# A change to a kernel

A Trainium2 kernel in raw Bass. Each change is traced through the code before it is run; then its result is given, and at the end why.

## The inputs

From the reference program:

~~~python
kernel_name = 'mk_decoder_postln_d1_seqx_r4_0a7646'
~~~

The reference program's inputs, by name, type and shape:

~~~text
x: float32 [2, 512, 256]
ctx_768: float32 [2, 1024, 192]
mask_BxS_bk0: bool [2, 512]
L0_attn_Wq: float32 [256, 256]
L0_attn_bq: float32 [256]
L0_attn_Wk: float32 [256, 256]
L0_attn_bk: float32 [256]
L0_attn_Wv: float32 [256, 256]
L0_attn_bv: float32 [256]
L0_attn_Wo: float32 [256, 256]
L0_attn_bo: float32 [256]
L0_xattn_Wq: float32 [256, 256]
L0_xattn_Wkv: float32 [512, 192]
L0_ffn_W_r: float32 [256, 256]
L0_ffn_W_k: float32 [256, 256]
L0_ffn_W_v: float32 [256, 256]
L0_ffn_mu_r: float32 [256]
L0_ffn_mu_k: float32 [256]
~~~

## The kernel

This version passes the check below. Parts that the changes do not touch are left out, as marked.

~~~python
from contextlib import ExitStack
import concourse.bass as bass
from concourse import mybir
F32 = mybir.dt.float32
BF16 = mybir.dt.bfloat16
I32 = mybir.dt.int32
U8 = mybir.dt.uint8
ALU = mybir.AluOpType
ACT = mybir.ActivationFunctionType
AX = mybir.AxisListType.X
P = 128
B, S, D = 2, 512, 256
H, HD = 16, 16
S2, DC = 1024, 192
CC = D // P
XC = 96
QT = S // P
KB = S // P
XKB = S2 // P
HG = 4
UNITS = H // HG
PAIRS = H // 2
VW = HD + 1
EPS = 1e-5
QSCALE = float(HD) ** -0.5
Q_PARTS = (0, 0, 0, 1, 1, 2)
K_PARTS = (2, 0, 1, 0, 1, 0)
SPLIT_ROWS = HD * len(Q_PARTS)
MAX_ROW = SPLIT_ROWS
MAX_ROWS = 2 * HG
CROSS_ROWS = SPLIT_ROWS + MAX_ROWS
SELF_ROWS = CROSS_ROWS + 3
PRING = 6
SELF_A = B * PAIRS
CROSS_A = B * UNITS
SELF_U = B * UNITS
LAST = QT - 1
def plan():
    at_step = list(range(SELF_A + UNITS)) + [None, None] + list(range(SELF_A + UNITS, SELF_A + CROSS_A))
    when = {a: s for s, a in enumerate(at_step) if a is not None}
    last_step = max(when.values()) + 3
    def proj(w, b, halves=1):
        return [("proj", w, b, dc, half) for dc in range(CC) for half in range(halves)]
    def two(kind, b):
        return [(kind, b, n) for n in range(2)]
    order = [("proj", "q", 0, 0, 0), ("proj", "k", 0, 0, 0)]
    xval = [[("xval", b, n) for n in range(XKB // 2)] for b in range(B)]
    split = (proj("q", 0) + proj("k", 0))[1::2] + proj("q", 1) + proj("k", 1) + proj("x", 0, 2) + proj("x", 1, 2)
    split[3], split[4] = split[4], split[3]
    beside = two("val", 0) + [None] + xval[0] + [("ctxsum", 0), ("mean", 0)] + two("val", 1) + [("ctxsum", 1)]
    early = {0: [split[0], beside[0], split[1]], 1: [split[2], beside[1]], 2: [split[3], beside[3]],
             3: [split[4], beside[4]], 4: [split[5], beside[5]], 5: [split[6], beside[6]],
             6: [split[7], ("ctxsum", 0), ("mean", 0)], 7: [split[8], ("val", 1, 0)], 8: [split[9], ("val", 1, 1)],
             9: [("ctxsum", 1), ("bias", 0), split[10]], 10: [split[11], ("bias", 1)], 11: [split[12]], 12: [split[13]]}
    first = when[SELF_A - 1] + 3
    placed = {
        first - 7: {1: two("attnT", 0), 5: two("wo", 0)},
        first - 6: {1: [("lnA", 1, 0)], 5: [("lnB", 1, 0)]},
        first - 5: {1: two("x1T", 0), 5: proj("c", 0), 7: [("qxread", 0)]},
        first - 4: {1: [("fill", 0)]},
        first + 1: {0: two("attnT", 1), 2: [xval[1][0]], 3: two("wo", 1), 5: [("lnA", 1, 1)], 6: [xval[1][1]]},
        first + 2: {0: [("lnB", 1, 1), xval[1][2]], 1: two("x1T", 1), 2: [xval[1][3]], 4: proj("c", 1),
                    5: [("qxread", 1)], 6: [("mean", 1)]},
        first + 3: {1: [("fill", 1)]},
        first + 4: {6: [("select", 0), ("rare", 0)], 7: [("lnA", 2, 0)]},
        first + 5: {2: [("lnB", 2, 0)], 4: two("x2T", 0), 5: [("mixA", 0)], 7: [("mixB", 0)]},
        first + 6: {1: two("fk", 0), 4: two("fr", 0), 7: [("fv", 0, 0)]},
        first + 7: {1: [("fv", 0, 1)], 2: [("lnA", 3, 0)], 6: [("lnB", 3, 0)]},
    }
    for s in range(last_step + 1):
        todo = early.get(s, [])
        for i in range(8):
            if s < len(at_step) and at_step[s] is not None:
                order.append(("A", at_step[s], i))
            a = next((a for a in when if when[a] == s - 2), None)
            if a is not None:
                order.append(("B", a, i))
            m = next((a for a in when if when[a] == s - 1), None)
            if i == 3 and m is not None:
                order.append(("M", m))
            if i in (1, 4, 6) and todo:
                order.append(todo.pop(0))
            order += placed.get(s, {}).get(i, [])
            if s >= 4 and s % 2 == 0 and (s - 4) // 2 < SELF_U and 2 <= i < 2 + KB:
                u = (s - 4) // 2
                order.append(("C", u, i - 2))
                if i == 1 + KB:
                    order += [("O", u)]
            if s >= 4 and s % 2 == 0 and (s - 4) // 2 < SELF_U and i == 6:
                order.append(("norm", (s - 4) // 2))
                if s == PAIRS + 2:
                    order.append(("kxread", 0))
            c = next((a for a in when if when[a] == s - 3 and a >= SELF_A), None)
            if c is not None:
                u = SELF_U + c - SELF_A
                if i < 4:
                    order += [("C", u, 2 * i), ("C", u, 2 * i + 1)]
                if i == 3:
                    order.append(("O", u))
                if i == 5:
                    order.append(("norm", u))
        if s == when[SELF_A - 1] + 2:
            order.append(("kxread", 1))
    b = B - 1
    order += [("select", b), ("rare", b), ("lnA", 2, b), ("lnB", 2, b)] + two("x2T", b) + [("mixA", b), ("mixB", b)]
    order += two("fk", b) + two("fr", b) + two("fv", b) + [("lnA", 3, b), ("lnB", 3, b)]
    return order
def decoder_layer(nc, x, xT, ctxT, mask, wqk, cols, wv, bv, wo, bo, xwqT, xwkvT, wrT, wkT, wvT, k_rows, q_rows, ident,
                  out):
    order = plan()
    items = [e for e in order if e[0] in ("proj", "val", "xval", "mean", "norm", "attnT", "wo", "x1T", "x2T", "fk",
                                          "fr", "fv")]
    nth = {e: n for n, e in enumerate(items)}
    ON_ACT = ("xval", "mean", "attnT", "x1T", "x2T", "fk", "fr")
    rank = {}
    for e in items:
        rank[e] = sum(1 for f in items[:nth[e] + 1] if (f[0] in ON_ACT) == (e[0] in ON_ACT))
    splits = [e for e in items if e[0] == "proj"]
    split_no = {e: k for k, e in enumerate(splits)}
    ln_no = {e[1:]: n + 1 for n, e in enumerate(e for e in order if e[0] == "lnA")}
    def fast(e):
        return e[1] == "c" or e in splits[:2]
    split_rank = {e: sum(1 for f in splits[:split_no[e] + 1] if fast(f) == fast(e)) for e in splits}
    ctx = ExitStack()
    with ctx:
        def sb(name, shape, dt=F32):
            return ctx.enter_context(nc.sbuf_tensor(name, shape, dt))
        def ps(name, shape, dt=F32):
            return ctx.enter_context(nc.psum_tensor(name, shape, dt))
        def sem(name):
            return ctx.enter_context(nc.semaphore(name))
        ops = [sb(f"ops{b}", [P, 2, H, S], BF16) for b in range(B)]
        kx = [ops[b][:, :, :, :].rearrange("p a h t -> p (a h t)").rearrange("p (h t) -> p h t", h=H) for b in range(B)]
        probs = sb("probs", [P, PRING * KB * S])
        pself = probs[:, :].rearrange("p (r k t) -> p r k t", r=PRING, k=KB)
        pcross = probs[:, :].rearrange("p (u j k t) -> p u j k t", u=3, j=HG, k=XKB)
        RARE = 2
        v_self = sb("v_self", [P, B * KB * H * VW])
        vs = v_self[:, :].rearrange("p (b k h d) -> p b k h d", b=B, k=KB, h=H)
        v_cross = sb("v_cross", [P, B, XKB, H, VW])
        x_sb = sb("x_sb", [P, B, QT, D])
        xT_sb = sb("xT_sb", [P, B, CC, S])
        ctx_sb = sb("ctx_sb", [P, 2, S2])
        attn = sb("attn", [P, B, QT, D])
        w_qk = sb("w_qk", [P, CC, 2 * D])
        w_v, w_o, w_xq = (sb(f"w{n}", [P, CC, D]) for n in ("v", "o", "xq"))
        w_kv = sb("w_kv", [XC, 2, 2 * D])
        qx0 = sb("qx0", [P, H, P], BF16)
        qx = [qx0[:, :, :], w_qk[:, :, :].rearrange("p c n -> p (c n)").bitcast(BF16).rearrange("p (h t) -> p h t", h=H)]
        q32 = sb("q32", [P, 2, S])
        parts = sb("parts", [P, 2, 3, S], BF16)
        outT = sb("outT", [P, S])
        identf = sb("identf", [P, P])
        identb = sb("identb", [P, P], BF16)
        cols_sb = sb("cols_sb", [P, 4, CC])
        bq_c, bk_c, mur_c, muk_c = (cols_sb[:, n, :] for n in range(4))
        bv_r, bo_r = sb("bv_r", [P, D]), sb("bo_r", [P, D])
        om_r, om_k = sb("om_r", [P, CC]), sb("om_k", [P, CC])
        meanv = sb("meanv", [P, B, D])
        csum = sb("csum", [XC, 2])
        csum_r = sb("csum_r", [XC, 2, P])
        mx = sb("mx", [P, 2, 8])
        mparts = sb("mparts", [P, 2, QT, HG, 2], BF16)
        rden = sb("rden", [P, QT, HG])
        stats = sb("stats", [P, QT, 6])
        mv = sb("mv", [P, QT, 2])
        ve = sb("ve", [P, QT])
        rstd = sb("rstd", [P, QT])
        nhalf = sb("nhalf", [P, QT])
        minus = sb("minus", [P, HG])
        mask_q = sb("mask_q", [P, B, QT], U8)
        mask_row = sb("mask_row", [1, B, QT, P], U8)
        live = sb("live", [1, B, QT])
        weight = sb("weight", [1, B, QT])
        behind = sb("behind", [1, B])
        count_i = sb("count_i", [1, B], I32)
        xm = sb("xm", [P, HG, 2])
        xmax = sb("xmax", [P, HG])
        xres = sb("xres", [P, HG])
        xparts = sb("xparts", [P, HG, 2], BF16)
        xrd = sb("xrd", [P, HG])
        cmax = sb("cmax", [P, HG])
# ... lines 183 to 188 left out
        def in_room(t):
            n = B * CC * t
            a = room[:, cursor[0]:cursor[0] + n].rearrange("p (b c t) -> p b c t", b=B, c=CC)
            cursor[0] += n
            return a
# ... lines 194 to 199 left out
        GROUPS = len(Q_PARTS)
        scr = {w: nc.dram_tensor(f"scr_{w}", [B, CC, GROUPS, HD, H // CC, S2 if w == "x" else S], BF16).ap()
# ... lines 202 to 206 left out
        INIT = 7
# ... lines 208 to 226 left out
        X = [{n: sem(f"x{n}{b}") for n in ("a_full", "a_max", "max2", "parts", "turned", "rows", "b_full", "exp", "c_done",
                                           "outT", "n_full", "n_done")} for b in range(B)]
        XTOT = {"a_full": 32, "a_max": 32, "parts": 12, "max2": 4, "turned": 4, "rows": 4, "b_full": 32, "exp": 32, "c_done": 4,
# ... lines 230 to 232 left out
        def bank(e):
            return psN[:, nth[e] % 2, :]
        def wait_emptied(eng, e):
            eng.wait_ge(act_emptied if e[0] in ON_ACT else dve_emptied, rank[e])
        def wait_split(eng, e):
            eng.wait_ge(dve_split if fast(e) else pool_split, split_rank[e])
        def wait_written(eng, k):
            eng.wait_ge(scr_written[k % 2], 16 * 3 * (k // 2 + 1))
        def cross(a):
            return (a - SELF_A) // UNITS, (a - SELF_A) % UNITS
        job = []
        for s in range(UNITS + 2):
            for i in range(8):
                if s < UNITS:
                    job.append(("A", s, i))
                if i < 4 and s >= 2:
                    job += [("C", s - 2, 2 * i), ("C", s - 2, 2 * i + 1)]
                if i == 3:
                    if s >= 2:
                        job += [("O", s - 2), ("norm", s - 2)]
                    if 1 <= s <= UNITS:
                        job.append(("M", s - 1))
                if i >= 4 and 1 <= s <= UNITS:
                    job.append(("B", s - 1, i - 4))
            if 1 <= s <= UNITS:
                job += [("B", s - 1, i) for i in range(4, 8)]
        def rare_tiles(eng, b, first=None):
            eng.wait_ge(count_ready, 1)
            count = eng.value_load(count_i[0:1, b:b + 1], min_val=0, max_val=QT - 1)
            with eng.If(count > 0):
                if first:
                    first()
                with eng.Fori(0, count) as n:
                    def at(name, c):
                        return n * XTOT[name] + c
                    eng.wait_ge(gate[b], n + 1)
                    eng.sem_inc(passed, 1)
                    yield (LAST - 1) - n, at
                if first:
                    eng.memset(gate_pad[:, :], 0.0).then_inc(rare_over[b], 1)
                eng.wait_ge(rare_over[b], 1)
        block = ctx.enter_context(nc.Block())
        @block.sync
        def _(sp):
            def load(dst, src, s):
                sp.dma_start(dst, src).then_inc(s, 16)
            def wide(w):
                return w.rearrange("(c p) n -> p c n", p=P)
            def stacked(w, b, dc):
                return scr[w][b, dc].rearrange("g d h t -> (g d) h t")
# ... lines 283 to 289 left out
            load(w_kv[:, :, :], xwkvT.rearrange("(c p) n -> p c n", p=XC), in_ctx)
            for e in order:
                if e[0] == "proj":
                    _, w, b, dc, half = e
                    k = split_no[e]
# ... lines 295 to 303 left out
                    if w == "k":
                        for op, split in ((0, k - 1), (1, k)):
                            wait_written(sp, split)
                            load(ops[b][0:SPLIT_ROWS, op, 8 * dc:8 * dc + 8, :], stacked("qk"[op], b, dc), rows_in[b][dc])
                elif e == ("ctxsum", 1):
                    sp.wait_ge(bank_full, nth[("mean", 0)] + 1)
                    sp.wait_ge(csum_ready, 1)
                    load(ctx_sb[0:XC, :, :], ctxT[1].rearrange("(c p) t -> p c t", p=XC), in_ctx)
                elif e[0] == "kxread":
                    b = e[1]
                    last = split_no[("proj", "x", b, CC - 1, 1)]
                    wait_written(sp, last)
                    wait_written(sp, last - 1)
                    sp.wait_ge(b_full, 8 * PAIRS * (b + 1))
                    for dc in range(CC):
                        load(kx[b][0:SPLIT_ROWS, 8 * dc:8 * dc + 8, :], stacked("x", b, dc), kx_in[b])
                        load(kx[b][MAX_ROW:CROSS_ROWS, :, dc * S:dc * S + S], k_rows[0:MAX_ROWS, :, :], kx_in[b])
                elif e[0] == "qxread":
                    b = e[1]
                    last = split_no[("proj", "c", b, CC - 1, 0)]
                    wait_written(sp, last)
                    wait_written(sp, last - 1)
                    for dc in range(CC):
                        load(qx[b][0:SPLIT_ROWS, 8 * dc:8 * dc + 8, :], stacked("c", b, dc)[:, :, LAST * P:S], qx_in[b])
                    if b == B - 1:
                        sp.wait_ge(c_done, SELF_U)
                        for dst, src in ((w_k2, wkT), (w_r, wrT), (w_v2, wvT)):
                            load(dst, wide(src), in_ffn)
                elif e[0] == "rare":
                    b = e[1]
                    for t, at in rare_tiles(sp, b):
                        for dc in range(CC):
                            load(qx[b][0:SPLIT_ROWS, 8 * dc:8 * dc + 8, :], stacked("c", b, dc)[:, :, bass.ts(t, P)],
                                 qx_in[b])
                elif e[0] == "lnB" and e[1] == 3:
                    sp.wait_ge(ln_done, ln_no[e[1:]])
                    load(out[e[2]].rearrange("(q p) d -> p q d", p=P), x_sb[:, e[2], :, :], stored)
            sp.wait_ge(stored, 16 * B)
        @block.gpsimd
        def _(pool):
            steps = [0]
            def step(ins):
                steps[0] += 1
                ins.then_inc(pool_step, 1)
                pool.wait_ge(pool_step, steps[0])
# ... lines 349 to 352 left out
            pool.memset(nhalf[:, :], -0.5).then_inc(init_done, 1)
            for e in order:
                if e[0] == "bias":
                    b = e[1]
                    pool.wait_ge(in_late, 16 * 5)
                    for q in range(QT):
                        ins = pool.tensor_tensor(x_sb[:, b, q, :], x_sb[:, b, q, :], bo_r[:, :], ALU.add)
                    ins.then_inc(residual, 1)
                elif e[0] == "proj" and not fast(e):
                    k = split_no[e]
                    pool.wait_ge(dve_emptied, rank[e])
# ... lines 364 to 369 left out
                    pool.tensor_tensor(pt[:, 2, :], v, pt[:, 1, :], ALU.subtract).then_inc(pool_split, 1)
                elif e[0] == "lnA":
                    pool.wait_ge(init_done, INIT)
                    pool.wait_ge(var_ready, ln_no[e[1:]])
# ... lines 374 to 392 left out
        def _(act):
# ... lines 394 to 403 left out
            act.dma_start(bo_r[:, :], bo.rearrange("(a n) -> a n", a=1).broadcast_to([P, D])).then_inc(in_late, 16)
            act.dma_start(w_o[:, :, :], wo.rearrange("(c p) n -> p c n", p=P)).then_inc(in_late, 16)
            act.dma_start(w_xq[:, :, :], xwqT.rearrange("(c p) n -> p c n", p=P)).then_inc(in_late, 16)
            act.wait_ge(in_ident, 16)
            act.activation(identb[:, :], identf[:, :], ACT.Copy).then_inc(init_done, 1)
            for e in order:
                kind = e[0]
                if kind == "B":
                    _, a, i = e
                    n = 8 * a + i
                    if a < SELF_A:
                        head = 2 * a + i // 4
                        if i % 4 == 0 and head >= PRING:
                            act.wait_ge(c_done, (head - PRING) // HG + 1)
                        dst = pself[:, head % PRING, i % 4, :]
                    else:
                        u = a - SELF_A + SELF_U
                        if i == 0:
                            act.wait_ge(c_done, u - 1)
# ... lines 423 to 426 left out
                elif kind == "M":
                    a = e[1]
                    act.wait_ge(max_turned, a + 1)
                    if a < SELF_A:
                        b, h = a // PAIRS, 2 * (a % PAIRS)
                        act.activation(ops[b][MAX_ROW:CROSS_ROWS, 0, h:h + 2, :],
                                       psT[0:MAX_ROWS, a % 2, :].unsqueeze(1).broadcast_to([MAX_ROWS, 2, S]), ACT.Copy)\
# ... lines 434 to 439 left out
                elif kind == "O":
                    u = e[1]
                    act.wait_ge(c_done, u + 1)
                    if u >= 1:
                        act.wait_ge(bank_full, nth[("norm", u - 1)] + 1)
                    w = S if u < SELF_U else P
                    act.activation(outT[:, 0:w], psC[:, 0:w], ACT.Copy).then_inc(outT_ready, 1)
                elif kind in ON_ACT:
                    act.wait_ge(bank_full, nth[e] + 1)
                    bk_ = bank(e)
                    if kind == "xval":
                        _, b, i = e
                        for j in range(2):
                            ins = act.activation(v_cross[:, b, 2 * i + j, :, 0:HD],
                                                 bk_[:, j * D:j * D + D].rearrange("p (h d) -> p h d", h=H), ACT.Copy)
                    elif kind == "mean":
                        ins = act.activation(meanv[:, e[1], :], bk_[:, 0:D], ACT.Copy)
                    elif kind == "x2T":
                        ins = act.activation(x2T[:, e[1], e[2], 1:S + 1], bk_, ACT.Copy)
                    elif kind == "fr":
                        ins = act.activation(attn[:, e[1], 2 * e[2]:2 * e[2] + 2, :].rearrange("p q d -> p (q d)"), bk_,
                                             ACT.Tanh, scale=0.5)
                    else:
                        ins = act.activation(xT_sb[:, e[1], e[2], :], bk_, ACT.Relu if kind == "fk" else ACT.Copy)
                    ins.then_inc(act_emptied, 1)
                elif kind == "fill":
                    b = e[1]
                    act.wait_ge(bank_full, nth[("attnT", b, CC - 1)] + 1)
                    wait_emptied(act, ("mean", b))
                    act.activation(attn[:, b, :, :], meanv[:, b, :].unsqueeze(1).broadcast_to([P, QT, D]), ACT.Copy)\
                       .then_inc(filled, 1)
                elif kind == "mixA":
                    b = e[1]
                    wait_emptied(act, ("x2T", b, CC - 1))
                    act.wait_ge(om_ready, 2)
                    act.wait_ge(pad_ready, 1)
                    for om, mixed in ((om_k, xk), (om_r, xr)):
                        for cc in range(CC):
                            act.activation(mixed[:, b, cc, :], x2T[:, b, cc, 0:S], ACT.Copy, scale=om[:, cc:cc + 1])\
                               .then_inc(mix_prev, 1)
                elif kind == "rare":
                    b = e[1]
                    for t, at in rare_tiles(act, b):
                        for f in job:
                            if f[0] == "B":
                                _, g, i = f
                                act.wait_ge(X[b]["b_full"], at("b_full", 8 * g + i + 1))
                                if g >= 1 and i == 0:
                                    act.wait_ge(X[b]["c_done"], at("c_done", g))
                                act.activation(pcross[:, RARE, i // 2, 4 * (i % 2):4 * (i % 2) + 4, :]
                                               .rearrange("p k t -> p (k t)"), psB[:, i % 2, :], ACT.Exp)\
                                   .then_inc(X[b]["exp"], 1)
                            elif f[0] == "M":
                                g = f[1]
                                act.wait_ge(X[b]["turned"], at("turned", g + 1))
                                act.activation(qx[b][MAX_ROW:CROSS_ROWS, HG * g:HG * g + HG, :],
                                               psT[0:MAX_ROWS, 0, 0:P].unsqueeze(1).broadcast_to([MAX_ROWS, HG, P]),
                                               ACT.Copy).then_inc(X[b]["rows"], 1)
                            elif f[0] == "O":
                                g = f[1]
                                act.wait_ge(X[b]["c_done"], at("c_done", g + 1))
                                if g >= 1:
                                    act.wait_ge(X[b]["n_full"], at("n_full", g))
                                act.activation(outT[:, 0:P], psC[:, 0:P], ACT.Copy).then_inc(X[b]["outT"], 1)
        @block.vector
        def _(dve):
            steps = [0]
            def step(ins):
                steps[0] += 1
                ins.then_inc(dve_step, 1)
                dve.wait_ge(dve_step, steps[0])
            dve.memset(psC[:, :], 0.0).then_inc(init_done, 1)
            for at_e, e in enumerate(order):
                kind = e[0]
                if e == ("A", 0, 0):
                    for q in range(QT):
                        ins = dve.memset(weight[0:1, :, q:q + 1], float(QT - 1 - q))
                    dve.wait_ge(in_mask, 32)
                    step(dve.tensor_reduce(live[0:1, :, :], mask_row[0:1, :, :, :], AX, ALU.max))
                    step(dve.tensor_tensor(live[0:1, :, :], live[0:1, :, :], weight[0:1, :, :], ALU.mult))
                    step(dve.tensor_reduce(behind[0:1, :], live[0:1, :, :], AX, ALU.max))
                    dve.tensor_scalar(count_i[0:1, :], behind[0:1, :], 0.0, None, ALU.add).then_inc(count_ready, 1)
                    dve.wait_ge(in_qk, 16 * 3)
                    dve.tensor_scalar(om_r[:, :], mur_c, -1.0, 1.0, ALU.mult, ALU.add).then_inc(om_ready, 1)
                    dve.tensor_scalar(om_k[:, :], muk_c, -1.0, 1.0, ALU.mult, ALU.add).then_inc(om_ready, 1)
                if kind == "A":
                    _, a, i = e
                    n = 8 * a + i
                    if i == 0 and a >= 2:
                        dve.wait_ge(max_parts, a - 1)
                    dve.wait_ge(a_full, n + 1)
                    dve.tensor_reduce(mx[:, a % 2, i:i + 1], psA[:, n % 2, :], AX, ALU.max).then_inc(a_max, 1)
                elif kind == "M":
                    a = e[1]
                    m = mx[:, a % 2, :].rearrange("p (j q) -> p j q", j=2 if a < SELF_A else HG)
                    dve.wait_ge(a_max, 8 * (a + 1))
                    if a < 2:
                        dve.wait_ge(init_done, INIT)
                    else:
                        dve.wait_ge(max_turned, a - 1)
                    if a < SELF_A:
                        j = 2 * (a % 2)
                        o = [mparts[:, a % 2, :, j:j + 2, part].rearrange("p q j -> p j q") for part in range(2)]
                    else:
                        dve.wait_ge(max_parts, a)
                        step(dve.tensor_reduce(cmax[:, :], m, AX, ALU.max))
                        m = cmax[:, :]
                        o = [mparts[:, a % 2, 0, :, part] for part in range(2)]
                    step(dve.tensor_scalar(o[0], m, -1.0, None, ALU.mult))
                    dve.scalar_tensor_tensor(out=o[1], in0=m, scalar=-1.0, in1=o[0], op0=ALU.mult, op1=ALU.subtract)\
                       .then_inc(max_parts, 1)
                elif kind == "ctxsum":
                    b = e[1]
                    dve.wait_ge(in_ctx, 16 * (2 + b))
                    step(dve.tensor_reduce(csum[:, :], ctx_sb[0:XC, :, :], AX, ALU.add))
                    if b:
                        dve.wait_ge(bank_full, nth[("mean", 0)] + 1)
                    dve.tensor_scalar(csum_r[:, :, :], csum[:, :].unsqueeze(2).broadcast_to([XC, 2, P]), 1.0 / S2,
                                      None, ALU.mult).then_inc(csum_ready, 1)
                elif kind == "fk":
                    wait_emptied(dve, e)
                    act_ = xT_sb[:, e[1], e[2], :]
                    dve.tensor_tensor(act_, act_, act_, ALU.mult).then_inc(squared, 1)
                elif kind in ("proj", "val", "norm", "wo", "fv"):
                    dve.wait_ge(bank_full, nth[e] + 1)
                    bk_ = bank(e)
                    if kind == "proj":
                        _, w, b, dc, half = e
                        k = split_no[e]
                        if k >= 2:
                            wait_split(dve, splits[k - 2])
                        v, pt = q32[:, k % 2, :], parts[:, k % 2, :, :]
                        if w == "q":
                            ins = dve.tensor_scalar(v, bk_, bq_c[:, dc:dc + 1], QSCALE, ALU.add, ALU.mult)
                        elif w == "k":
                            ins = dve.tensor_scalar(v, bk_, bk_c[:, dc:dc + 1], None, ALU.add)
                        else:
                            ins = dve.tensor_scalar(v, bk_, QSCALE if w == "c" else 1.0, None, ALU.mult)
                        ins.then_inc(dve_emptied, 1)
                        if fast(e):
                            dve.wait_ge(dve_emptied, rank[e])
                            if k >= 2:
                                wait_written(dve, k - 2)
                            step(dve.tensor_copy(pt[:, 0, :], v))
                            step(dve.tensor_tensor(v, v, pt[:, 0, :], ALU.subtract))
                            step(dve.tensor_copy(pt[:, 1, :], v))
                            dve.tensor_tensor(pt[:, 2, :], v, pt[:, 1, :], ALU.subtract).then_inc(dve_split, 1)
                    elif kind == "val":
                        _, b, half = e
                        dve.wait_ge(in_v, 16 * 3)
                        for j in range(2):
                            ins = dve.tensor_tensor(vs[:, b, 2 * half + j, :, 0:HD],
                                                    bk_[:, j * D:j * D + D].rearrange("p (h d) -> p h d", h=H),
                                                    bv_r[:, :].rearrange("p (h d) -> p h d", h=H), ALU.add)
                        ins.then_inc(dve_emptied, 1)
                    elif kind == "norm":
                        u = e[1]
                        tiles = QT if u < SELF_U else 1
                        b, g = u % SELF_U // UNITS, u % UNITS
                        turned = bk_.rearrange("p (q j c) -> p q j c", q=QT, j=HG)
                        if u:
                            wait_emptied(dve, ("norm", u - 1))
                        step(dve.reciprocal(rden[:, 0:tiles, :], turned[:, 0:tiles, :, HD]))
                        for q in range(tiles):
                            dst = attn[:, b, q, :] if u < SELF_U else tile_att[:, b, :]
                            ins = dve.tensor_tensor(
                                dst[:, 64 * g:64 * g + 64].rearrange("p (j d) -> p j d", j=HG),
                                turned[:, q, :, 0:HD], rden[:, q, :].unsqueeze(2).broadcast_to([P, HG, HD]), ALU.mult)
                        ins.then_inc(dve_emptied, 1)
                    elif kind == "wo":
                        _, b, half = e
                        dve.wait_ge(residual, b + 1)
                        r = x_sb[:, b, 2 * half:2 * half + 2, :].rearrange("p q d -> p (q d)")
                        dve.tensor_tensor(r, bk_, r, ALU.add).then_inc(dve_emptied, 1)
                    else:
# ... lines 615 to 621 left out
                        step(dve.scalar_tensor_tensor(out=r, in0=sl, scalar=0.5, in1=r, op0=ALU.mult, op1=ALU.add))
                elif kind == "lnA":
                    _, which, b = e
                    n = ln_no[e[1:]]
                    if which == 1:
                        wait_emptied(dve, ("wo", b, 1))
                    if which == 2:
                        dve.wait_ge(filled, b + 1)
# ... lines 630 to 637 left out
                    step(ins)
                    dve.tensor_scalar(ve[:, :], mv[:, :, 1], EPS, None, ALU.add).then_inc(var_ready, 1)
                elif kind == "lnB":
                    _, which, b = e
                    n = ln_no[e[1:]]
# ... lines 643 to 647 left out
                elif kind == "select":
                    b = e[1]
                    dve.wait_ge(filled, b + 1)
                    wait_emptied(dve, ("norm", SELF_U + UNITS * b + UNITS - 1))
                    step(dve.copy_predicated(attn[:, b, LAST, :], mask_q[:, b, LAST:QT].broadcast_to([P, D]),
                                             tile_att[:, b, :]))
# ... lines 654 to 662 left out
                elif kind == "rare":
                    b = e[1]
                    def settle():
                        done = order[:at_e]
                        def count(k):
                            return sum(1 for f in done if f[0] == k)
                        for s, n in ((a_max, count("A")), (exp_done, count("B")), (max_rows, count("M")),
                                     (outT_ready, count("O")), (c_done, count("O")), (filled, b + 1),
                                     (act_emptied, sum(1 for f in done if f[0] in ON_ACT)),
                                     (dve_emptied, sum(1 for f in done if f in nth and f[0] not in ON_ACT))):
                            dve.wait_ge(s, n)
                        dve.memset(gate_pad[:, :], 0.0).then_inc(gate[b], 1)
                    for t, at in rare_tiles(dve, b, settle):
                        for f in job:
                            if f[0] == "A":
                                _, g, i = f
                                if i == 0 and g >= 1:
                                    dve.wait_ge(X[b]["max2"], at("max2", g))
                                dve.wait_ge(X[b]["a_full"], at("a_full", 8 * g + i + 1))
                                dve.tensor_reduce(xm[:, i // 2, i % 2:i % 2 + 1], psA[:, i % 2, :], AX, ALU.max)\
                                   .then_inc(X[b]["a_max"], 1)
                                if i == 7:
# ... lines 685 to 687 left out
                                    dve.tensor_reduce(xmax[:, :], xm[:, :, :], AX, ALU.max).then_inc(X[b]["max2"], 1)
                            elif f[0] == "norm":
                                g = f[1]
                                dve.wait_ge(X[b]["n_full"], at("n_full", g + 1))
# ... lines 692 to 714 left out
        def _(pe):
            def project(e, terms):
                bk_ = bank(e)
                for c0, c1, pairs in terms:
                    for n, (l, r) in enumerate(pairs):
                        ins = pe.matmul(bk_[:, c0:c1], l, r, start=(n == 0), stop=(n == len(pairs) - 1))
                ins.then_inc(bank_full, 1)
            def by_tile(e, source, w):
                half = e[2]
                project(e, [(j * D, j * D + D, [(source(c, slice((2 * half + j) * P, (2 * half + j + 1) * P)), w[:, c, :])
                                                for c in range(CC)]) for j in range(2)])
            def turn(e, sources):
                bk_ = bank(e)
                for q, src in enumerate(sources):
                    ins = pe.transpose(bk_[:, q * P:q * P + P], src, identf[:, :])
                ins.then_inc(bank_full, 1)
            for e in order:
                kind = e[0]
                if e in nth and nth[e] >= 2:
                    wait_emptied(pe, items[nth[e] - 2])
                if kind == "proj":
                    _, w, b, dc, half = e
                    if w == "x":
# ... lines 738 to 741 left out
                    if w == "c":
                        pe.wait_ge(in_late, 16 * 5)
                        wait_emptied(pe, ("x1T", b, CC - 1))
                        wt = w_xq[:, :, :]
                    else:
# ... lines 747 to 750 left out
                    project(e, [(0, S, [(wt[:, c, dc * P:dc * P + P], xT_sb[:, b, c, :]) for c in range(CC)])])
                elif kind == "val":
                    pe.wait_ge(in_v, 16 * 3)
                    by_tile(e, lambda c, t: xT_sb[:, e[1], c, t], w_v)
                elif kind == "xval":
                    _, b, i = e
                    pe.wait_ge(in_ctx, 16 * (2 + b))
                    project(e, [(j * D, j * D + D, [(ctx_sb[0:XC, c, (2 * i + j) * P:(2 * i + j + 1) * P],
                                                     w_kv[:, c, D:2 * D]) for c in range(2)]) for j in range(2)])
                elif kind == "mean":
                    pe.wait_ge(csum_ready, e[1] + 1)
                    project(e, [(0, D, [(csum_r[:, c, :], w_kv[:, c, D:2 * D]) for c in range(2)])])
                elif kind == "norm":
                    u = e[1]
                    pe.wait_ge(outT_ready, u + 1)
                    turn(e, [outT[:, q * P:q * P + P] for q in range(QT if u < SELF_U else 1)])
                elif kind == "attnT":
                    _, b, dc = e
                    wait_emptied(pe, ("norm", UNITS * b + UNITS - 1))
                    turn(e, [attn[:, b, q, dc * P:dc * P + P] for q in range(QT)])
                elif kind == "wo":
                    pe.wait_ge(in_late, 16 * 5)
                    wait_emptied(pe, ("attnT", e[1], CC - 1))
                    by_tile(e, lambda c, t: xT_sb[:, e[1], c, t], w_o)
                elif kind in ("x1T", "x2T"):
                    _, b, dc = e
                    pe.wait_ge(ln_done, ln_no[(1 if kind == "x1T" else 2, b)])
                    turn(e, [x_sb[:, b, q, dc * P:dc * P + P] for q in range(QT)])
                elif kind == "fk":
# ... lines 780 to 789 left out
                elif kind == "A":
# ... lines 791 to 794 left out
                    if a < SELF_A:
                        b, h, q = a // PAIRS, 2 * (a % PAIRS) + i // 4, i % 4
                        if i == 0 and a % 4 == 0:
                            pe.wait_ge(rows_in[b][(a % PAIRS) // 4], 16 * 2)
                            pe.wait_ge(in_const[b], 16 * 2)
                        rows, keys = ops[b][0:SELF_ROWS, 0, h, q * P:q * P + P], ops[b][0:SELF_ROWS, 1, h, :]
                    else:
                        b, g = cross(a)
                        h, half = HG * g + i // 2, i % 2
                        if i == 0 and g == 0:
                            pe.wait_ge(kx_in[b], 16 * 2 * CC)
                            pe.wait_ge(qx_in[b], 16 * CC)
# ... lines 807 to 818 left out
                elif kind == "B":
# ... lines 820 to 825 left out
                    if a < SELF_A:
                        b, h, kb = a // PAIRS, 2 * (a % PAIRS) + i // 4, i % 4
                        ins = pe.matmul(psB[:, n % 2, :], ops[b][0:SELF_ROWS, 1, h, kb * P:kb * P + P],
                                        ops[b][0:SELF_ROWS, 0, h, :], start=True, stop=True)
# ... lines 830 to 837 left out
                elif kind == "C":
                    _, u, kb = e
                    b, g = u % SELF_U // UNITS, u % UNITS
                    if kb == 0:
                        pe.wait_ge(exp_done, 16 * (u + 1) if u < SELF_U else 8 * (u - SELF_U + SELF_A + 1))
                        pe.wait_ge(init_done, INIT)
                        if u:
                            pe.wait_ge(outT_ready, u)
                        if g == 0:
                            wait_emptied(pe, ("val", b, 1) if u < SELF_U else ("xval", b, XKB // 2 - 1))
                    blocks = KB if u < SELF_U else XKB
                    for j in range(HG):
                        if u < SELF_U:
                            vals, exps, w = vs[:, b, kb, HG * g + j, :], pself[:, (HG * u + j) % PRING, kb, :], S
                        else:
# ... lines 853 to 857 left out
                elif kind == "rare":
                    b = e[1]
                    for t, at in rare_tiles(pe, b):
                        for f in job:
                            if f[0] == "A":
                                _, g, i = f
                                if g == 0 and i == 0:
                                    pe.wait_ge(qx_in[b], at("qx", 16 * 2 * CC))
                                if 8 * g + i >= 2:
# ... lines 867 to 891 left out
                            elif f[0] == "C":
# ... lines 893 to 900 left out
                                if kb == XKB - 1:
                                    ins.then_inc(X[b]["c_done"], 1)
                            elif f[0] == "norm":
                                g = f[1]
                                pe.wait_ge(X[b]["outT"], at("outT", g + 1))
# ... lines 906 to 909 left out
def kernel(**inputs):
# ... lines 911 to 914 left out
    def arr(name):
        return np.asarray(inputs[name])
    def by_head(b):
        return np.ascontiguousarray(b.reshape(CC, H // CC, HD).transpose(2, 1, 0).reshape(P, CC))
    def columns(w):
        return np.ascontiguousarray(w.reshape(-1, CC, H // CC, HD).transpose(0, 1, 3, 2).reshape(-1, D))
    def T(a):
        return np.ascontiguousarray(np.swapaxes(a, -1, -2))
    slopes = (np.float32(1) / np.float32(2) ** (np.arange(H, dtype=np.float32) / np.float32(H))).astype(np.float32)
    term = slopes[:, None] * np.arange(S, dtype=np.float32)[None, :]
    hi = term.astype(ml_dtypes.bfloat16)
    mid = (term - hi.astype(np.float32)).astype(ml_dtypes.bfloat16)
    low = (term - hi.astype(np.float32) - mid.astype(np.float32)).astype(ml_dtypes.bfloat16)
    one = np.ones_like(hi)
    mine = [one * (np.arange(H) % HG == r // 2).astype(ml_dtypes.bfloat16)[:, None] for r in range(MAX_ROWS)]
    k_rows = np.stack(mine + [hi, mid, low])
    q_rows = np.stack([0 * one] * MAX_ROWS + [one, one, one])
    kvT = T(arr("L0_xattn_Wkv"))
    data = {
        "x": arr("x"), "xT": T(arr("x")), "ctxT": T(arr("ctx_768")), "mask": arr("mask_BxS_bk0"),
        "w_qk": np.concatenate([columns(arr("L0_attn_Wq")), columns(arr("L0_attn_Wk"))], axis=1),
        "cols": np.concatenate([by_head(arr("L0_attn_bq")), by_head(arr("L0_attn_bk")), T(arr("L0_ffn_mu_r").reshape(CC, P)),
                                T(arr("L0_ffn_mu_k").reshape(CC, P))], axis=1), "wv": arr("L0_attn_Wv"), "bv": arr("L0_attn_bv"), "wo": arr("L0_attn_Wo"),
        "bo": arr("L0_attn_bo"), "xwqT": columns(T(arr("L0_xattn_Wq"))), "xwkvT": np.concatenate([columns(kvT[:, :D]), kvT[:, D:]], axis=1),
        "wrT": T(arr("L0_ffn_W_r")), "wkT": T(arr("L0_ffn_W_k")), "wvT": T(arr("L0_ffn_W_v")),
# ... lines 940 to 943 left out
    for name, a in data.items():
        a = np.ascontiguousarray(a)
        arrays[f"in_{name}"] = a
        args.append(nc.dram_tensor(f"in_{name}", a.shape, mybir.dt.from_np(a.dtype), kind="ExternalInput").ap())
    args.append(nc.dram_tensor("out_x", (B, S, D), F32, kind="ExternalOutput").ap())
# ... lines 949 to 951 left out
~~~

## The check

Each version is built for the chip and then run in the instruction-level simulator with its race detector on. The run must end, and the outputs must be finite and agree with the reference within bounds. A version can fail by a data race, a semaphore race, a deadlock, NaN or inf, wrong values, a read of memory that it has not written, or a refusal by the build. The simulator fills memory that was never written with NaN and refuses most reads of bytes that still belong to an earlier tile.

## Change 1, to the kernel above

~~~diff
--- before.py
+++ after.py
@@ -35,6 +35,7 @@
 CROSS_A = B * UNITS
 SELF_U = B * UNITS
 LAST = QT - 1
+M_AT = 2
 def plan():
     at_step = list(range(SELF_A + UNITS)) + [None, None] + list(range(SELF_A + UNITS, SELF_A + CROSS_A))
     when = {a: s for s, a in enumerate(at_step) if a is not None}
@@ -43,24 +44,26 @@
         return [("proj", w, b, dc, half) for dc in range(CC) for half in range(halves)]
     def two(kind, b):
         return [(kind, b, n) for n in range(2)]
-    order = [("proj", "q", 0, 0, 0), ("proj", "k", 0, 0, 0)]
     xval = [[("xval", b, n) for n in range(XKB // 2)] for b in range(B)]
-    split = (proj("q", 0) + proj("k", 0))[1::2] + proj("q", 1) + proj("k", 1) + proj("x", 0, 2) + proj("x", 1, 2)
-    split[3], split[4] = split[4], split[3]
-    beside = two("val", 0) + [None] + xval[0] + [("ctxsum", 0), ("mean", 0)] + two("val", 1) + [("ctxsum", 1)]
-    early = {0: [split[0], beside[0], split[1]], 1: [split[2], beside[1]], 2: [split[3], beside[3]],
-             3: [split[4], beside[4]], 4: [split[5], beside[5]], 5: [split[6], beside[6]],
-             6: [split[7], ("ctxsum", 0), ("mean", 0)], 7: [split[8], ("val", 1, 0)], 8: [split[9], ("val", 1, 1)],
-             9: [("ctxsum", 1), ("bias", 0), split[10]], 10: [split[11], ("bias", 1)], 11: [split[12]], 12: [split[13]]}
+    q, k, px = ([proj(w, b, n) for b in range(B)] for w, n in (("q", 1), ("k", 1), ("x", 2)))
+    order = [q[0][0], k[0][0], q[0][1]] + two("val", 0) + xval[0] + [k[0][1]]
     first = when[SELF_A - 1] + 3
     placed = {
+        1: {2: [q[1][0]], 6: [k[1][0]]},
+        2: {1: [("bias", 0), ("bias", 1)], 5: [q[1][1]]},
+        3: {2: [k[1][1]], 6: [px[0][0]]},
+        5: {2: [px[0][1]], 6: [px[0][2]]},
+        7: {2: [px[0][3]], 4: [("ctxsum", 0)], 5: [("val", 1, 0)], 7: [("mean", 0)]},
+        8: {3: [("ctxsum", 1)]},
+        9: {2: [("val", 1, 1)], 4: [px[1][0]], 6: [xval[1][0]]},
         first - 7: {1: two("attnT", 0), 5: two("wo", 0)},
-        first - 6: {1: [("lnA", 1, 0)], 5: [("lnB", 1, 0)]},
+        first - 6: {1: [("lnA", 1, 0)], 5: [("lnB", 1, 0), px[1][1]]},
         first - 5: {1: two("x1T", 0), 5: proj("c", 0), 7: [("qxread", 0)]},
-        first - 4: {1: [("fill", 0)]},
-        first + 1: {0: two("attnT", 1), 2: [xval[1][0]], 3: two("wo", 1), 5: [("lnA", 1, 1)], 6: [xval[1][1]]},
-        first + 2: {0: [("lnB", 1, 1), xval[1][2]], 1: two("x1T", 1), 2: [xval[1][3]], 4: proj("c", 1),
-                    5: [("qxread", 1)], 6: [("mean", 1)]},
+        first - 4: {1: [("fill", 0)], 5: [px[1][2]]},
+        first - 3: {2: [px[1][3]], 4: [xval[1][1]], 6: [xval[1][2]]},
+        first - 1: {2: [xval[1][3]], 6: [("mean", 1)]},
+        first + 1: {0: two("attnT", 1), 3: two("wo", 1), 5: [("lnA", 1, 1)]},
+        first + 2: {0: [("lnB", 1, 1)], 1: two("x1T", 1), 4: proj("c", 1), 5: [("qxread", 1)]},
         first + 3: {1: [("fill", 1)]},
         first + 4: {6: [("select", 0), ("rare", 0)], 7: [("lnA", 2, 0)]},
         first + 5: {2: [("lnB", 2, 0)], 4: two("x2T", 0), 5: [("mixA", 0)], 7: [("mixB", 0)]},
@@ -68,28 +71,25 @@
         first + 7: {1: [("fv", 0, 1)], 2: [("lnA", 3, 0)], 6: [("lnB", 3, 0)]},
     }
     for s in range(last_step + 1):
-        todo = early.get(s, [])
+        m = next((a for a in when if when[a] == s - 1), None)
+        if m is not None:
+            order.append(("chain", m))
         for i in range(8):
             if s < len(at_step) and at_step[s] is not None:
                 order.append(("A", at_step[s], i))
             a = next((a for a in when if when[a] == s - 2), None)
             if a is not None:
                 order.append(("B", a, i))
-            m = next((a for a in when if when[a] == s - 1), None)
-            if i == 3 and m is not None:
+            if i == M_AT and m is not None:
                 order.append(("M", m))
-            if i in (1, 4, 6) and todo:
-                order.append(todo.pop(0))
             order += placed.get(s, {}).get(i, [])
-            if s >= 4 and s % 2 == 0 and (s - 4) // 2 < SELF_U and 2 <= i < 2 + KB:
-                u = (s - 4) // 2
-                order.append(("C", u, i - 2))
-                if i == 1 + KB:
-                    order += [("O", u)]
-            if s >= 4 and s % 2 == 0 and (s - 4) // 2 < SELF_U and i == 6:
-                order.append(("norm", (s - 4) // 2))
-                if s == PAIRS + 2:
-                    order.append(("kxread", 0))
+            u, odd = (s - 4) // 2, (s - 4) % 2
+            if 0 <= u < SELF_U and not odd and i % 2 == 0:
+                order.append(("C", u, i // 2))
+                if i == 6:
+                    order.append(("O", u))
+            if 0 <= u < SELF_U and odd and i == 0:
+                order.append(("norm", u))
             c = next((a for a in when if when[a] == s - 3 and a >= SELF_A), None)
             if c is not None:
                 u = SELF_U + c - SELF_A
@@ -99,6 +99,8 @@
                     order.append(("O", u))
                 if i == 5:
                     order.append(("norm", u))
+        if s == PAIRS + 2:
+            order.append(("kxread", 0))
         if s == when[SELF_A - 1] + 2:
             order.append(("kxread", 1))
     b = B - 1
@@ -529,7 +531,7 @@
                         dve.wait_ge(max_parts, a - 1)
                     dve.wait_ge(a_full, n + 1)
                     dve.tensor_reduce(mx[:, a % 2, i:i + 1], psA[:, n % 2, :], AX, ALU.max).then_inc(a_max, 1)
-                elif kind == "M":
+                elif kind == "chain":
                     a = e[1]
                     m = mx[:, a % 2, :].rearrange("p (j q) -> p j q", j=2 if a < SELF_A else HG)
                     dve.wait_ge(a_max, 8 * (a + 1))
~~~

### Trace

1. The hunks in order.
 - `M_AT = 2`: a new constant, the slot index of `M` within a step.
 - Prologue of `plan`: `early`, `split` and `beside` are removed. `order` now opens with q(0,0), k(0,0), q(0,1), both `val` 0 items, four `xval` 0 items, then k(0,1). This touches psN bank parity, `rank`, `split_no`, `q32`/`parts` parity and `scr_written`.
 - `placed`: gains steps 1, 2, 3, 5, 7, 8, 9 and spreads batch 1's x projections over `first - 6` to `first - 3`. `xval` 1 and `mean` 1 move earlier. `attnT` 1 stays at `first + 1`, slot 0.
 - Loop: a `chain` item opens each step, `M` moves to slot 2, C(u) goes to slots 0, 2, 4, 6, O to slot 6, and `norm` to slot 0 of the following odd step.
 - `kxread` 0 moves to the end of step 10.
 - Vector: the branch `kind == "M"` becomes `kind == "chain"`.

2. Do the projection pairs still suit the sync queue's `for op, split in ((0, k - 1), (1, k))`? Split numbers are q00=0, k00=1, q01=2, k01=3, q10=4, k10=5, q11=6, k11=7. Each k has its own q directly before it, so `k - 1` names the right write. x0 takes 8 to 11, x1 takes 12, 13, 16, 17, c0 takes 14, 15 and c1 takes 18, 19. `kxread` 1 waits on splits 17 and 16, one of each parity, with cumulative counts 16 * 3 * 9 on both. `fast` still picks q00 and k00 as `splits[:2]`. This holds.

3. Does the interleaving of c0 between x1 items block Vector? For c00, `wait_written(dve, 12)` needs 48 * 7 on parity 0. Split 12 is placed at step 9, so its write stands in the sync queue before `kxread` 0. For c01, split 13 stands at step 12, behind `kxread` 0, which needs `b_full` of 64. B(7) ends at step 9, so that count comes without c01. Pool's wait lines are left out; nothing printed forms a cycle there.

4. Is `ctx_sb` reloaded too early? The sync queue waits for `bank_full, nth[("mean", 0)] + 1` and `csum_ready, 1`. All x0 projections (the last at step 7 slot 2) and the `xval` 0 items precede `mean` 0 (step 7 slot 7) in TensorE order. The Trainium skill's TensorE page says matmuls complete in program order, so the count covers those reads. `ctxsum` 1 waits for `in_ctx` of 48. Batch 1's printed `xval` wait is 48 as well. Closed.

5. Is the `chain`/`M` split sound? Take a=5: `chain` 5 opens step 6 and waits for `a_max` 48, reached in step 5, and `max_turned` 4, given by M(3) in step 4. A(6, 0) follows it on Vector, and M(5) stands at step 6 slot 2 on TensorE. For a=0 the wait is `init_done, INIT`; the printed increments, ScalarE's, Pool's and Vector's among them, precede those engines' `order` loops. For a=19, `chain` opens step 20; step 22 finds no item with `when` 21, so no extra chain arises. TensorE's own `M` lines are left out. No name lacks a handler: Vector takes `chain`, ScalarE keeps `M`.

6. Does the moved C starve the probability ring? C(u) starts at step 2u+4 and waits for `exp_done` 16(u+1), whose last B stood in step 2u+3. ScalarE's wait for head 4u+6 is `c_done` of (4u)//4 + 1 = u+1. That B stands in step 2u+5, after C(u) ends at step 2u+4 slot 6. For head 4u+4 the wait is u, also met. O(u) waits for `norm` u-1 at step 2u+3, which is earlier. The middle trip u=3 gives C at step 10, O at step 10, `norm` 3 at step 11.

7. Does the new place of `norm` precede every item that waits for it? TensorE's `attnT` has `wait_emptied(pe, ("norm", UNITS * b + UNITS - 1))`, which is `norm` 3 for b=0 and `norm` 7 for b=1. `first` is `when[15] + 3`, that is 18. For b=0 `attnT` stands at step 11 slot 1, and `norm` 3 at step 11 slot 0, so it comes earlier.

8. For b=1, `attnT` stands at `first + 1` = 19, slot 0. `norm` 7 satisfies (s-4)//2 = 7 with `odd` true at s=19, and `i == 0` makes it slot 0 as well. Within one slot, `order += placed.get(s, {}).get(i, [])` runs before `order.append(("norm", u))`. The list therefore reads attnT(1,0), attnT(1,1), norm 7. Before the change `norm` 7 stood at step 18 slot 6, ahead of both.

9. Can the wait be met some other way? `wait_emptied` chooses `dve_emptied`, since `norm` is not in `ON_ACT`, and waits for `rank[norm 7]`, the count of Vector's emptied items up to and including `norm` 7. Vector increments `dve_emptied` once per such item, in `order`, so the value stays at `rank[norm 7] - 1` until its `norm` 7 branch finishes. That branch begins with `dve.wait_ge(bank_full, nth[e] + 1)`. TensorE raises `bank_full` only after the attnT transposes and then norm 7's `turn(...)`. TensorE is stopped at the wait before attnT(1,0), so neither transposes nor norm 7 is issued. ScalarE also stops at attnT's `bank_full`. The cycle is TensorE to Vector to TensorE, independent of timing.

10. The remaining places. Could an earlier cycle or collision come first? `bias` at step 2 waits for `in_late` of 80, whose DMAs are issued ahead of ScalarE's loop. `fill` 0 at step 14 waits for attnT 0 and `mean` 0, both earlier. `kxread` 1 at step 17 needs `b_full` of 128, complete in step 17. The `xT_sb` overwrite for batch 0 at step 11 follows `bank_full`, which covers the q, k and val reads. No earlier failure appears in the printed lines.

11. The forecast: the kernel should stop at step 19, with TensorE waiting for `norm` 7 before reaching the instruction that feeds it. This is certain on every schedule, while the other moves close on printed waits. A hang is expected.

Verdict before the run: it deadlocks (chance of passing: 3 in 100).

### Result

The version deadlocked.

~~~text
DeadlockException: Deadlock detected!
simulate(): machine quiescent with 20 timeline(s) still parked — deadlock:
  core 0 I-1012: parked on SemWait { wait: SyncWait { sync_type: semaphore, id: 110, ant_name: Some("bank_full"), wait_mode: sem_ge_imm, wait_value: Some(46), wait_reg: None }, receive_overhead_ns: 8 }
  core 0 I-170: parked on SemWait { wait: SyncWait { sync_type: semaphore, id: 113, ant_name: Some("dve_split"), wait_mode: sem_ge_imm, wait_value: Some(5), wait_reg: None }, receive_overhead_ns: 0 }
  core 0 I-2224: parked on SemWait { wait: SyncWait { sync_type: semaphore, id: 110, ant_name: Some("bank_full"), wait_mode: sem_ge_imm, wait_value: Some(48), wait_reg: None }, receive_overhead_ns: 11 }
  core 0 I-420: parked on SemWait { wait: SyncWait { sync_type: semaphore, id: 135, ant_name: Some("var_ready"), wait_mode: sem_ge_imm, wait_value: Some(2), wait_reg: None }, receive_overhead_ns: 35 }
  core 0 I-4239: parked on SemWait { wait: SyncWait { sync_type: semaphore, id: 111, ant_name: Some("dve_emptied"), wait_mode: sem_ge_imm, wait_value: Some(32), wait_reg: None }, receive_overhead_ns: 29 }
[cut]
~~~

## Trying a fix

Steps 8 and 9 found it. `dve_emptied` 32 is `rank` of `norm` 7, TensorE's wait before `attnT` 1; `bank_full` 46 is ScalarE's wait there, 48 Vector's for `norm` 7. `attnT` 1 must follow `norm` 7; slot 1 does, as for batch 0.

~~~diff
--- before.py
+++ after.py
@@ -63,5 +63,5 @@
         first - 3: {2: [px[1][3]], 4: [xval[1][1]], 6: [xval[1][2]]},
         first - 1: {2: [xval[1][3]], 6: [("mean", 1)]},
-        first + 1: {0: two("attnT", 1), 3: two("wo", 1), 5: [("lnA", 1, 1)]},
+        first + 1: {1: two("attnT", 1), 3: two("wo", 1), 5: [("lnA", 1, 1)]},
         first + 2: {0: [("lnB", 1, 1)], 1: two("x1T", 1), 4: proj("c", 1), 5: [("qxread", 1)]},
         first + 3: {1: [("fill", 1)]},
~~~

With `attnT` 1 in slot 1 of step 19, TensorE issues `norm` 7 first and Vector can raise `dve_emptied` to 32. `wo` 1 in slot 3 still follows. `nth` and the bank parity change only among these three items, and both are derived from `order`. The remaining risk is a later fault, in the cross tiles or around `rare`, that the hang hid; the printed waits there give no sign of one. Chance of passing: 88 in 100.

The patched version passed the check.

The pass confirms that the cycle at step 19 is gone and that the order change hid no second fault that the check finds; the patched version was not run on a chip. The patch cures the fault, with slightly more order than needed: `attnT` 1 now also follows C(8, 0), C(8, 1), A(19, 1) and B(17, 1) in TensorE's queue. The change's other moves stay, though no run tested each alone.

## Why change 1 failed

The rule comes from the code: every engine walks `order` and stops at each wait, so an instruction that a wait needs, directly or through another engine, must not stand behind that wait in the same queue. TensorE issues both `attnT` and the transposes of `norm`. Before the change `norm` 7 stood in slot 6 of step 18, ahead of step 19. A chip would hang too (not run); the Trainium skill's page on debugging hangs lists unsatisfiable waits.

The trace in hindsight. The forecast was right, by the real cause. Steps 8 and 9 decided it: the items share slot 0 of step 19, and only Vector's `norm` 7 can supply the missing increment.

Step 1's summary is wrong in two details that do not bear on the verdict: `px[1][0]` stands at step 9, so only the other three x projections of batch 1 lie in `first - 6` to `first - 3`, and `chain` opens only the steps that have an `m` (1 to 20 and 23 to 26), not each step.

The result settles step 10's doubt as to an earlier stop: TensorE reached the step 19 wait. The patched version clears the other moves together, under the simulator only. Step 5 rested partly on left-out lines, TensorE's `M` and part of `INIT`; the split into `chain` and `M` is unchanged in the patched version. Step 10 did too: only three of the five DMAs behind `in_late` of 80 are printed. Step 3 says that Pool's wait lines are left out, but one of them, `pool.wait_ge(dve_emptied, rank[e])`, is printed. So step 11 says too much where it has the other moves close on printed waits.

To carry over. When one list orders every engine's queue and an item moves, check on every trip the items that wait for it if it moves later, and the items that it waits for if it moves earlier; within a shared slot, the order of the append lines decides whether producer precedes consumer.
